# A change to a kernel

A Trainium2 kernel in raw Bass. Each change is traced through the code before it is run; then its result is given, and at the end why.

## The inputs

From the reference program:

~~~python
kernel_name = 'mk_decoder_postln_d1_seqx_r4_b64eb7'
~~~

The reference program's inputs, by name, type and shape:

~~~text
x: float32 [16, 256, 256]
ctx_1024: float32 [16, 256, 256]
L0_attn_w_qkv: float32 [768, 256]
L0_attn_w_out: float32 [256, 256]
L0_xattn_wq_w: float32 [256, 256]
L0_xattn_wq_b: float32 [256]
L0_xattn_wk_w: float32 [256, 256]
L0_xattn_wk_b: float32 [256]
L0_xattn_wv_w: float32 [256, 256]
L0_xattn_wv_b: float32 [256]
L0_ffn_router_prob: float32 [4, 512, 4]
L0_ffn_norm_w: float32 [256]
L0_ffn_norm_b: float32 [256]
L0_ffn_q_w: float32 [256, 256]
L0_ffn_q_b: float32 [256]
L0_ffn_k_w: float32 [256, 256]
L0_ffn_k_b: float32 [256]
L0_ffn_v_w: float32 [256, 256]
L0_ffn_v_b: float32 [256]
L0_ffn_o_w: float32 [256, 256]
L0_ffn_o_b: float32 [256]
~~~

## The kernel

This version passes the check below. Parts that the changes do not touch are left out, as marked.

~~~python
from contextlib import ExitStack
import concourse.bass as bass
from concourse import mybir
F32 = mybir.dt.float32
BF16 = mybir.dt.bfloat16
ALU = mybir.AluOpType
ACT = mybir.ActivationFunctionType
AX = mybir.AxisListType
NB, S, D = 16, 256, 256
P = 128
H1, D1 = 16, D // 16
H3, D3 = 8, D // 8
# ... lines 13 to 19 stand in the diff
Q3_USED = (256, 192, 128, 128, 64, 64, 64, 64)
ROWS3 = 4
T3_COLS = tuple(Q3_USED[u] + Q3_USED[ROWS3 + u] for u in range(ROWS3))
def rows3(u):
# ... lines 24 to 27 left out
LAG = {"P": 0, "A": 1, "B": 2, "C1": 2, "C": 3}
CONST_COLS = {}
_at = 0
for _name, _n in (("ident", 128), ("band", 128), ("causal", 128), ("bandT", 128),
                  ("pick1", H1), ("pick3", H3)):
# ... lines 33 to 35 left out
def build(nc, xT, x, ctxT, consts, w1_qkvT, w1_oT, w2_q, w2_k, w2_vT, b2, bv2, w3_qT, w3_kT, w3_vT,
          w3_oT, b3, bv3, bo3, out):
    with ExitStack() as ctx:
        def sb(name, shape, dt=F32):
            return ctx.enter_context(nc.sbuf_tensor(name, shape, dt))
        def psum(name, shape):
# ... lines 42 to 48 stand in the diff
        W3q, W3k, W3v, W3o = (sb(n, [P, 2, D]) for n in ("W3q", "W3k", "W3v", "W3o"))
        B2 = sb("B2", [P, 2, 2])
        W2qk, Bqk = sb("W2qk", [P, 2, D]), sb("Bqk", [P, 3])
        bk_wide, Wqbk = sb("bk_wide", [P, 2, P]), sb("Wqbk", [P, D])
# ... lines 53 to 56 left out
        CST = sb("CST", [P, CONST_W])
        ident = CST[:, CONST_COLS["ident"][0]:CONST_COLS["ident"][1]]
        identb = sb("identb", [P, P], BF16)
        MASKS = {"mask_q0": ("causal",) * 4, "mask_k0": ("bandT",) * 2}
        masks = {n: sb(n, [P, P * len(MASKS[n])], BF16) for n in MASKS}
# ... lines 62 to 64 left out
        XT = sb("XT", [P, 2, S])
        XR = sb("XR", [P, 2, D])
        parts1 = sb("parts1", [P, 2, 3, 2, S], BF16)
        rest1 = sb("rest1", [P, 2, 2 * S])
        V1 = sb("V1", [P, 2, 2, H1, 32])
        Q1, K1 = sb("Q1", [P, 2, H1, S], BF16), sb("K1", [P, 2, H1, S], BF16)
        nmax1 = sb("nmax1", [P, 2, H1])
        unused = sb("unused", [P, H1, S])
# ... lines 73 to 77 left out
        ON1 = sb("ON1", [P, 2, S // 32, 2, D1])
        OT1 = sb("OT1", [P, 2, S])
        Y1, X1 = sb("Y1", [P, 2, D]), sb("X1", [P, 2, D])
        CT = sb("CT", [P, 2, S])
# ... lines 82 to 97 left out
        rsum3 = sb("rsum3", [P, 2, S])
        OT3 = sb("OT3", [P, 2, S])
# ... lines 100 to 108 left out
        acc = psum("acc", [P, 2, 2, S])
        misc = psum("misc", [P, 2, 512])
        w1_in, w1v_in, consts_in, weights_in, weights3_in = (
            sem(n) for n in ("w1_in", "w1v_in", "consts_in", "weights_in", "weights3_in"))
        xT_in, x_in, ctxT_in = sem("xT_in"), sem("x_in"), sem("ctxT_in")
        q_out1, k_out1, stacks1_in = (sem(n) for n in ("q_out1", "k_out1", "stacks1_in"))
        out_stored = sem("out_stored")
        const_ready, pool_ready = sem("const_ready"), sem("pool_ready")
        proj1, scores1, mrows1, scoresT1, pv1, attn1 = (
            sem(n) for n in ("proj1", "scores1", "mrows1", "scoresT1", "pv1", "attn1"))
        proj2, attn2 = sem("proj2"), sem("attn2")
        proj3, scores3, mrows3, scoresT3, pv3, attn3 = (
            sem(n) for n in ("proj3", "scores3", "mrows3", "scoresT3", "pv3", "attn3"))
        high1, mid1, exp1 = sem("high1"), sem("mid1"), sem("exp1")
# ... lines 123 to 128 left out
        low1, y3_ready, select1, x1b_ready = (
            sem(n) for n in ("low1", "y3_ready", "select1", "x1b_ready"))
# ... lines 131 to 134 left out
        folded2, fold_ready2 = sem("folded2"), sem("fold_ready2")
        max3, msplit3, mcopy3, norm3, ln3 = (
            sem(n) for n in ("max3", "msplit3", "mcopy3", "norm3", "ln3"))
# ... lines 138 to 140 left out
        FILLS = {"A2_0": ("r0", "A", max1, N_SC1, N_SC1 - 1), "A2_1": ("r1", "A", max1, N_SC1, N_SC1),
                 "V2": ("m1", "B", v2_ready, 1, 1),
                 "X1T": ("m0", "B", act2, N_ACT2, 1), "QK2": ("m0", "B", act2, N_ACT2, 3),
                 "Pq": ("a0", "P", evac1, N_EV1, 1), "S2": ("m0", "B", act2, N_ACT2, 5),
                 "C2_0": ("r0", "C", max3, N_SC3, N_SC3), "C2_1": ("r1", "C", max3, N_SC3, N_SC3),
                 "Pk": ("a1", "P", evac1, N_EV1, 2), "PT2": ("m0", "B", pT2, 1, 1),
                 "Y2": ("m0", "B", ln2, N_LN2, 2), "mT1": ("r0", "A", mcopy1, 2, 1),
                 "mT3": ("r1", "C", mcopy3, 1, 1), "Pv": ("m1", "P", v1_ready, 1, 1),
                 "C3_0": ("r0", "C", exp3, N_T3, N_T3), "C3_1": ("r1", "C", exp3, N_T3, N_T3),
                 "A3_2": ("r1", "A", exp1, N_T1, N_T1), "Z": ("m0", "C1", xn_ready, 4, 4),
                 "C4": ("m0", "C", ln3, N_LN3, 4), "C1q": ("m1", "C1", qk3_ready, N_QK3, 2),
                 "C1k": ("r0", "C1", qk3_ready, N_QK3, 4), "A4": ("m0", "A", ln1, N_LN1, 2),
                 "C1v": ("m1", "C1", v3_plain, 1, 1)}
        BANKS = {"m0": misc[:, 0, :], "m1": misc[:, 1, :], "r0": row_ps[:, 0, :], "r1": row_ps[:, 1, :],
                 "a0": acc[:, 0].rearrange("p i q -> p (i q)"), "a1": acc[:, 1].rearrange("p i q -> p (i q)"),
# ... lines 156 to 159 left out
        def bank_of(fill):
            return BANKS[FILLS[fill][0]]
        def fixed(t):
# ... lines 163 to 168 stand in the diff
        def bank_free(pe, t, fill):
            order = list(FILLS)
            n = order.index(fill)
            same = [m for m in range(len(order)) if FILLS[order[m]][0] == FILLS[fill][0]]
            if not fixed(t):
# ... lines 174 to 177 left out
            for m in same:
                _, stage, s, per, after = FILLS[order[m]]
                seq = min(t - LAG[stage] - (0 if m < n else 1), NB - 1)
                if seq >= 0:
                    pe.wait_ge(s, seq * per + after)
        def steps(eng, run):
            for t in range(4):
                run(t, t % 2)
            with eng.Fori(4, NB - 3, 2) as t:
                run(t, 0)
                run(t + 1, 1)
            for t in range(NB - 2, NB + LAG["C"]):
                run(t, t % 2)
        def wait_weights(eng, t):
            if fixed(t) and t == 1:
                eng.wait_ge(weights_in, 16 * 6)
            if fixed(t) and t == 2:
                eng.wait_ge(weights3_in, 16 * 10)
        block = ctx.enter_context(nc.Block())
        @block.sync
        def _(sp):
            n = 0
            def load(dst, src, landed):
                sp.dma_start(dst, src).then_inc(landed, 16)
            def load_weights(pairs, landed):
                for dst, src in pairs:
                    load(dst[:], src.rearrange("(k p) o -> p k o", p=P), landed)
            w1 = w1_qkvT.rearrange("(k p) o -> p k o", p=P)
            load(W1[:, :, 0:2 * D], w1[:, :, 0:2 * D], w1_in)
            load(XT[:], xT[:, :, 0:S], xT_in)
            load(W1[:, :, 2 * D:3 * D], w1[:, :, 2 * D:3 * D], w1v_in)
            load(CST[:], consts, consts_in)
            load_weights(((W1o, w1_oT), (W2k, w2_k), (W2q, w2_q), (W2v, w2_vT)), weights_in)
            load(B2[:], b2, weights_in)
            load(B2v[:], bv2.partition_broadcast(P), weights_in)
            def load_weights3():
# ... lines 214 to 216 left out
                sp.wait_ge(pool_ready, 8)
                for r0, r1, tile, f0, f1 in NESTED_OUT:
                    load(B3o[r0:r1, tile, f0:f1], bo3[f0:f1].partition_broadcast(r1 - r0), weights3_in)
            def run(t, odd):
# ... lines 221 to 255 stand in the diff
            steps(sp, run)
            sp.wait_ge(out_stored, 16 * NB)
        @block.gpsimd
        def _(pool):
            nc.gpsimd.memset(V1[:], 1.0).then_inc(pool_ready, 1)
            for zeroed in (XN, OT3, nmax3, nmaxp3, B3o):
                nc.gpsimd.memset(zeroed[:], 0.0).then_inc(pool_ready, 1)
            nc.gpsimd.memset(ones32[:], 1.0).then_inc(pool_ready, 1)
            nc.gpsimd.memset(minus_half[:], -0.5).then_inc(pool_ready, 1)
            pool.wait_ge(pool_ready, 8)
            def select(t, g, block):
                a = t - LAG["A"]
# ... lines 268 to 277 left out
            def low_part(rest, parts, mid, low, i, n):
                pool.wait_ge(mid, n)
                nc.gpsimd.tensor_tensor(parts[:, i, 2, :, :].rearrange("p m t -> p (m t)"), rest[:, i, :],
                                        parts[:, i, 1, :, :].rearrange("p m t -> p (m t)"),
                                        ALU.subtract).then_inc(low, 1)
            def root(i, ready, n, seq, norms=1):
                pool.wait_ge(ready, n)
# ... lines 285 to 288 left out
                nc.gpsimd.tensor_tensor(shift[:, i:i + norms, :], rstd[:, i:i + norms, :],
                                        nmean[:, i:i + 1, :].broadcast_to([P, norms, 2]), ALU.mult)\
                    .then_inc(rstd_ready[i], 1)
            def run(t, odd):
                wait_weights(pool, t)
                p, a, b, c1, c = (t - LAG[x] for x in ("P", "A", "B", "C1", "C"))
                if on("B", t):
                    root(0, ln1, N_LN1 * b + N_LN1, b)
                    pool.wait_ge(x1_ready, 2 * b + 2)
                    nc.gpsimd.tensor_tensor(X1b[:], X1[:], B2v[:].unsqueeze(1).broadcast_to([P, 2, D]), ALU.add)\
                        .then_inc(x1b_ready, 1)
                if on("C", t):
                    pool.wait_ge(v3_plain, c + 1)
                    nc.gpsimd.tensor_tensor(V3[:], V3_plain[:], B3v[:].unsqueeze(1).broadcast_to([P, 2, D]), ALU.add)\
                        .then_inc(v3_ready, 1)
                if on("P", t):
                    for i in range(2):
                        low_part(rest1, parts1, mid1, low1, i, 2 * p + i + 1)
                if on("B", t):
                    root(1, ln2, N_LN2 * b + N_LN2, b, norms=2)
                for g in range(4):
                    for block in range(2):
                        if on("A", t):
                            select(t, g, block)
                if on("C", t):
                    root(3, ln3, N_LN3 * c + N_LN3, c)
                if on("C1", t):
                    pool.wait_ge(x2_ready, 2 * c1 + 2)
                    if on("C", t):
# ... lines 318 to 321 left out
        def _(act):
            def mid_part(rest, parts, evac, n, mid, i):
                act.wait_ge(evac, n)
                nc.scalar.activation(parts[:, i, 1, :, :].rearrange("p m t -> p (m t)"), rest[:, i, :],
                                     ACT.Copy).then_inc(mid, 1)
            def norm_end(i, y, dst, seq, ready, root=None):
                act.wait_ge(rstd_ready[i if root is None else root], 2 * seq + 2)
                for q in range(2):
                    nc.scalar.activation(dst[:, q, :], y[:, q, :], ACT.Identity, bias=shift[:, i, q:q + 1],
                                         scale=rstd[:, i, q:q + 1]).then_inc(ready, 1)
            def biased(dst, fill):
                for m in range(2):
                    nc.scalar.activation(dst[:, m, :], bank_of(fill)[:, m * S:m * S + S],
# ... lines 335 to 340 stand in the diff
                act.wait_ge(proj1, 3 * t + 3)
                if fixed(t):
                    act.wait_ge(pool_ready, 1)
                wait(act, pv1, 4 * (t - LAG["A"]))
                nc.scalar.activation(V1[:, odd].rearrange("p k h e -> p (k h) e")[:, :, 0:D1],
                                     bank_of("Pv").rearrange("p (m d) -> p m d", d=D1),
# ... lines 347 to 358 stand in the diff
                    act.wait_ge(proj2, 4 * b + 1)
                    nc.scalar.activation(V2[:].rearrange("p m f -> p (m f)"), bank_of("V2"),
                                         ACT.Copy).then_inc(v2_ready, 1)
                    act.wait_ge(proj2, 4 * b + 2)
                    nc.scalar.activation(X1T[:].rearrange("p m t -> p (m t)"), bank_of("X1T"),
                                         ACT.Copy).then_inc(act2, 1)
                    act.wait_ge(proj2, 4 * b + 3)
                    biased(QK2, "QK2")
                if on("P", t):
                    high_part(t, 0, "Pq")
                    mid_part(rest1, parts1, evac1, N_EV1 * t + 1, mid1, 0)
                if on("B", t):
                    act.wait_ge(max2, 4 * b + 4)
                    for q, (lo, hi) in enumerate(((0, 128), (128, 384))):
# ... lines 373 to 376 left out
                if on("P", t):
                    high_part(t, 1, "Pk")
                if on("B", t):
                    act.wait_ge(attn2, 2 * b + 1)
                    nc.scalar.activation(PT2[:].rearrange("p c k -> p (c k)"), bank_of("PT2")[:, 0:384],
                                         ACT.Copy).then_inc(pT2, 1)
                a, c = t - LAG["A"], t - LAG["C"]
                if on("P", t):
                    mid_part(rest1, parts1, evac1, N_EV1 * t + 2, mid1, 1)
                for k in range(2):
                    if on("C", t):
# ... lines 388 to 394 left out
                    if on("P", t) and k == 0:
                        copy_V1(t, odd)
                    if on("B", t) and k == 1:
                        norm_end(2, Y2, Z2, b, z2_ready, root=1)
                for j in range(N_T1):
                    if on("A", t):
                        act.wait_ge(scoresT1, N_T1 * a + j + 1)
                        if j == 0:
                            wait(act, pv1, 4 * a)
                        nc.scalar.activation(PT1[:, j // 3, j % 3, :], BANKS[COL_BANKS1[j % 3]], ACT.Exp,
# ... lines 405 to 414 left out
                if on("C", t):
                    wait(act, out_stored, 16 * c)
                    norm_end(3, Y3, OUT, c, out_ready)
                if on("C1", t):
# ... lines 419 to 424 stand in the diff
            dve.wait_ge(consts_in, 16)
            cst = lambda n, lo=0, hi=P: CST[lo:hi, CONST_COLS[n][0]:CONST_COLS[n][1]]
# ... lines 427 to 440 stand in the diff
            def norm_aggregate(i, s, n):
                dve.wait_ge(s, n + 2)
                nc.vector.memset(fence[:, N_SC1 + i:N_SC1 + i + 1], 0.0)
                for q in range(2):
                    nc.vector.bn_aggr(mv[:, i, q, :], stats[:, i, q, :]).then_inc(s, 1)
            def norm_moments(i, s, n):
                dve.wait_ge(s, n + 4)
                nc.vector.tensor_scalar(vare[:, i, :], mv[:, i, :, 1], EPS, None, ALU.add).then_inc(s, 1)
                nc.vector.tensor_scalar(nmean[:, i, :], mv[:, i, :, 0], -1.0, None, ALU.mult).then_inc(s, 1)
            def norm_moments_twice(i, s, n):
                dve.wait_ge(s, n + 4)
                var = mv[:, i, :, 1]
                nc.vector.tensor_scalar(vare[:, i, :], var, EPS, 0.25, ALU.add, ALU.mult).then_inc(s, 1)
                nc.vector.tensor_scalar(vare[:, i + 1, :], var, 1.0 + EPS, EPS * EPS, ALU.mult, ALU.add).then_inc(s, 1)
                nc.vector.tensor_scalar(nmean[:, i, :], mv[:, i, :, 0], -1.0, None, ALU.mult).then_inc(s, 1)
# ... lines 456 to 465 left out
            def maxima3_first(c, us):
                for u in us:
                    dve.wait_ge(scores3, N_SC3 * c + u + 1)
                    nc.vector.tensor_reduce(nmax3[:, 0].rearrange("p (m u) -> p m u", m=2)[:, :, u],
                                            BANKS[ROW_BANKS3[u]].rearrange("p (m k) -> p m k", m=2),
# ... lines 471 to 475 left out
            def split_max3(c):
                each = nmax3[:].unsqueeze(2).broadcast_to([P, 2, ROWS3, H3])
# ... lines 478 to 485 left out
            def copy_max(mrow, fill, ready, n, copied):
                dve.wait_ge(ready, n)
                nc.vector.tensor_copy(mrow[MROW:P, :], bank_of(fill)[MROW:P, :].bitcast(BF16)[:, 0:S])\
                    .then_inc(copied, 1)
            def spread_max(mrow, dst, heads, copied, n):
                dve.wait_ge(copied, n)
                nc.vector.tensor_copy(dst, mrow[MROW:P, :].unsqueeze(1).broadcast_to([32, heads, S]))\
                    .then_inc(copied, 1)
            def row_maxima(j, heads, dst, scores, n, done):
                dve.wait_ge(scores, n)
                nc.vector.tensor_reduce(dst, row_ps[:, j % 2, :].rearrange("p (h k) -> p h k", h=heads),
# ... lines 497 to 506 left out
            def rest1_of(t, i, fill):
                dve.wait_ge(high1, 2 * t + i + 1)
                nc.vector.tensor_tensor(rest1[:, i, :], bank_of(fill), parts1[:, i, 0, :, :].rearrange(
                    "p m t -> p (m t)"), ALU.subtract).then_inc(evac1, 1)
            def divide1(a, half):
                done = N_NORM1 * a + 4 * half
                dve.wait_ge(pv1, 4 * a + 2 * half + 2)
                nc.vector.transpose(OS1[:, half].rearrange("p w b e -> p (w b e)"),
                                    acc[:, half].rearrange("p w q -> p (w q)")).then_inc(norm1, 1)
                dve.wait_ge(norm1, done + 1)
                nc.vector.reciprocal(rsum1[:, half], OS1[:, half, :, :, D1]).then_inc(norm1, 1)
                dve.wait_ge(norm1, done + 2)
                nc.vector.tensor_tensor(ON1[:, half].rearrange("p b w d -> p w b d"), OS1[:, half, :, :, 0:D1],
                                        rsum1[:, half].unsqueeze(3).broadcast_to([P, 2, S // 32, D1]),
                                        ALU.mult).then_inc(norm1, 1)
# ... lines 522 to 537 stand in the diff
                for q in range(2):
                    nc.vector.tensor_tensor_reduce(unused[:, q, :], X1[:, q, :], Wqbk[:], 1.0, 0.0,
                                                   ALU.mult, ALU.add, rowsum2[:, q:q + 1]).then_inc(rows2, 1)
                dve.wait_ge(rows2, 4 * b + 2)
                nc.vector.tensor_scalar(row2[:], rowsum2[:], Bqk[:, 2:3], None, ALU.add).then_inc(rows2, 1)
                nc.vector.tensor_scalar(row2_16[:], rowsum2[:], Bqk[:, 2:3], 1.0 / 16.0, ALU.add, ALU.mult)\
# ... lines 544 to 554 stand in the diff
                    norm_stats(0, Y1, ln1)
                for j in range(N_SC1):
                    if on("A", t) and j < 4:
                        row_maxima(j, 4, nmax1[:, 0, 4 * j:4 * j + 4], scores1, N_SC1 * a + j + 1, max1)
                    elif on("A", t):
                        masked_maxima(j, nmax1, scores1, N_SC1 * a + j + 1)
                    if on("B", t) and j == 0:
                        norm_aggregate(0, ln1, N_LN1 * b + 2)
                    if on("B", t) and j == 1:
                        norm_moments(0, ln1, N_LN1 * b + 2)
                if on("A", t):
# ... lines 566 to 572 stand in the diff
                if on("B", t):
                    dve.wait_ge(proj2, 4 * b + 4)
                    for q, (lo, hi) in enumerate(((0, 128), (128, 384))):
# ... lines 576 to 581 left out
                    nc.vector.scalar_tensor_tensor(out=bias2[:], in0=nmaxr2[:], scalar=1.0 / 16.0, in1=row2_16[:],
                                                   op0=ALU.mult, op1=ALU.add).then_inc(max2, 1)
                if on("C", t):
                    maxima3_first(c, (2, 3))
                    maxima3_last(c)
                    split_max3(c)
                if on("A", t):
# ... lines 589 to 595 stand in the diff
                if on("B", t):
                    dve.wait_ge(act2, N_ACT2 * b + 5)
                    nc.vector.reciprocal(rsum2[:], sum2[:]).then_inc(rec2, 1)
# ... lines 599 to 601 left out
                    wait(dve, z2_ready, 2 * b)
                    wait(dve, x2_ready, 2 * b)
                    for q in range(2):
                        nc.vector.scalar_tensor_tensor(out=Y2[:, q, :], in0=bank_of("Y2")[:, q * D:q * D + D],
                                                       scalar=rsum2[:, q:q + 1], in1=X1b[:, q, :],
                                                       op0=ALU.mult, op1=ALU.add).then_inc(ln2, 1)
                    dve.wait_ge(ln2, N_LN2 * b + 2)
                    norm_stats(1, Y2, ln2)
# ... lines 610 to 622 stand in the diff
                    for r0, r1, tile, f0, f1 in NESTED_OUT:
                        nc.vector.tensor_tensor(Y3[r0:r1, tile, f0:f1], bank_of("C4")[r0:r1, tile * D + f0:tile * D + f1],
                                                Y3[r0:r1, tile, f0:f1], ALU.add).then_inc(ln3, 1)
                    dve.wait_ge(ln3, N_LN3 * c + 4)
                    norm(3, Y3, ln3, N_LN3 * c, 4)
                if on("A", t):
# ... lines 629 to 637 left out
        def _(pe):
# ... lines 639 to 644 left out
            def features_by_token(fill, w, xt, q, parts=range(2)):
                for k in parts:
# ... lines 647 to 655 left out
            def project(t, fill, ready, n, w, xt, i, done):
                if i == 0:
                    pe.wait_ge(ready, n)
                    bank_free(pe, t, fill)
                last = tokens_by_feature(fill, w, xt, i)
                if i == 3:
                    last.then_inc(done, 1)
# ... lines 663 to 678 left out
                mm(bank[:, 0:D], XN[:, 1, 0:P], W3v[:, 1, :], start=False, stop=True)
                mm(bank[:, D:2 * D], XN[:, 0, P:S], W3v[:, 0, :], start=True, stop=True).then_inc(proj3, 1)
            def A2_scores(t, j, q1, k1):
# ... lines 682 to 688 stand in the diff
                    bank_free(pe, t, ("A2_0", "A2_1")[j])
                if j < 4:
                    mm(bank, identb[:], masks["mask_q0"][:], start=True, stop=False)
                    for u in range(4):
                        h = 4 * j + u
                        last = mm(bank[:, u * P:u * P + P], q1[0:MROW, h, 0:P], k1[0:MROW, h, 0:P],
                                  start=False, stop=(u == 3))
                else:
                    for u in range(2):
                        h = 2 * (j - 4) + u
                        last = mm(bank[:, u * S:u * S + S], q1[0:MROW, h, P:S], k1[0:MROW, h, :],
                                  start=True, stop=True)
                last.then_inc(scores1, 1)
            def C2_first(t):
                c = t - LAG["C"]
# ... lines 704 to 706 left out
                if fixed(t):
                    wait(pe, exp1, N_T1 * (min(t - LAG["A"], NB)))
                else:
                    pe.wait_ge(exp1, N_T1 * (t - LAG["A"]))
                for m in range(2):
                    for u in range(ROWS3):
                        last = mm(BANKS[ROW_BANKS3[u]][:, m * S:m * S + S], Q3[rows3(u), m, 0:P], K3[rows3(u), m, :],
# ... lines 714 to 716 left out
            def C2_last(t):
                c = t - LAG["C"]
# ... lines 719 to 722 left out
            def turn_max(t, stage, fill, split, nmaxp, ready):
                bank_free(pe, t, fill)
                pe.wait_ge(split, 2 * (t - LAG[stage]) + 2)
                rows = bank_of(fill)[MROW:P, :].bitcast(BF16)
                for q in range(2):
                    last = nc.tensor.transpose(rows[:, q * P:q * P + P], nmaxp[:, q, :], identb[:])
                last.then_inc(ready, 1)
            def turn_max3(t):
                bank_free(pe, t, "mT3")
                pe.wait_ge(msplit3, 2 * (t - LAG["C"]) + 2)
                rows = bank_of("mT3").bitcast(BF16)
# ... lines 734 to 737 left out
            def turn_X1(t):
                pe.wait_ge(x1_ready, 2 * (t - LAG["B"]) + 2)
                bank_free(pe, t, "X1T")
                turn("X1T", X1).then_inc(proj2, 1)
            def S2(t):
# ... lines 743 to 753 left out
                last.then_inc(proj2, 1)
            def V2_projection(t, i):
                if i == 0:
                    pe.wait_ge(ctxT_in, 16 * (t - LAG["B"]) + 16)
                    bank_free(pe, t, "V2")
                last = features_by_token("V2", W2v, CT, i // 2, (i % 2,))
                if i == 3:
                    last.then_inc(proj2, 1)
# ... lines 762 to 794 left out
            def C3_products(t, k):
                c = t - LAG["C"]
                if k == 0:
                    pe.wait_ge(v3_ready, c + 1)
                    if fixed(t):
                        pe.wait_ge(evac1, N_EV1 * min(t + 1, NB))
                        pe.wait_ge(norm1, N_NORM1 * min(t - LAG["A"], NB))
                        wait(pe, norm3, 8 * c)
                    else:
                        pe.wait_ge(evac1, N_EV1 * t + N_EV1)
                        pe.wait_ge(norm1, N_NORM1 * (t - LAG["A"]))
# ... lines 806 to 815 left out
                if k == 1:
                    last.then_inc(pv3, 1)
            def A3_scores(t, g, f, q1, k1):
# ... lines 819 to 826 left out
                else:
                    if not fixed(t) or t >= LAG["C"]:
                        pe.wait_ge(exp3, N_T3 * (t - LAG["C"]) + 4 + f)
                    if fixed(a):
                        wait(pe, exp1, N_T1 * a)
# ... lines 832 to 839 left out
                else:
                    for u in range(4):
                        h = 4 * g + u
                        last = mm(bank[:, u * P:u * P + P], k1[:, h, P:S], q1[:, h, P:S], start=True, stop=True)
                last.then_inc(scoresT1, 1)
            def A3_products(t, g, v1):
                a = t - LAG["A"]
                p = PT1[:, g, :, :]
                even = g % 2 == 0
                bank = acc[:, g // 2, g % 2, :]
                if g == 0:
                    pe.wait_ge(v1_ready, a + 1)
                    if fixed(t):
                        wait(pe, norm1, N_NORM1 * a)
                        pe.wait_ge(evac1, N_EV1 * min(t + 1, NB))
                if even and (not fixed(t) or t >= LAG["C"]):
                    pe.wait_ge(norm3, 8 * (t - LAG["C"]) + (6 if g == 0 else 8))
                pe.wait_ge(select1, N_SEL1 * a + 2 * g + 1)
                for u in range(4):
                    mm(bank[32 * u:32 * u + 32, :], v1[:, 0, 4 * g + u, :],
# ... lines 860 to 862 left out
                for u in range(4):
                    last = mm(bank[32 * u:32 * u + 32, P:S], v1[:, 1, 4 * g + u, :],
                              p[:, 2, u * P:u * P + P], start=False, stop=not even, skip_group_check=True)
                last.then_inc(pv1, 1)
            def P_v(t, i):
                if i == 0:
                    if fixed(t) and t == 0:
                        pe.wait_ge(w1v_in, 16)
                    bank_free(pe, t, "Pv")
                last = features_by_token("Pv", W1[:, :, 2 * D:3 * D], XT, i // 2, (i % 2,))
                if i == 3:
                    last.then_inc(proj1, 1)
            def A4(t, half):
                pe.wait_ge(norm1, N_NORM1 * (t - LAG["A"]) + (4, 8)[half])
                if half == 0:
                    bank_free(pe, t, "A4")
                for q in range(2):
                    last = mm(bank_of("A4")[:, q * D:q * D + D], OT1[:, half, q * P:q * P + P], W1o[:, half, :],
                              start=(half == 0 and q == 0), stop=(half == 1), skip_group_check=True)
                if half == 1:
                    last.then_inc(attn1, 1)
            def C4(t):
                pe.wait_ge(norm3, 8 * (t - LAG["C"]) + 8)
                bank_free(pe, t, "C4")
                bank = bank_of("C4")
                mm(bank[:, 0:D], OT3[:, 0, 0:P], W3o[:, 0, :], start=True, stop=False)
# ... lines 889 to 894 stand in the diff
                for m in range(2):
                    for k in range(2):
                        mm(wide[:, m * D:m * D + D], W2q[:, k, m * P:m * P + P], W2k[:, k, :], start=(k == 0), stop=(k == 1))
                for k in range(2):
                    mm(thin[:, 0:D], bk_wide[:, k, :], W2q[:, k, :], start=(k == 0), stop=(k == 1))
                for m in range(2):
                    for k in range(2):
                        mm(thin[:, D + m:D + m + 1], W2k[:, k, m * P:m * P + P], B2[:, 0, k:k + 1],
                           start=(k == 0), stop=(k == 1))
                for k in range(2):
                    last = mm(thin[:, D + 2:D + 3], bk_wide[:, k, :], B2[:, 0, k:k + 1], start=(k == 0), stop=(k == 1))
# ... lines 906 to 927 stand in the diff
                def scores(g, f):
                    if on("A", t):
                        A3_scores(t, g, f, q1, k1)
                def products(g):
                    if on("A", t):
                        A3_products(t, g, v1)
                for j in range(N_SC1):
                    if on("A", t):
                        A2_scores(t, j, q1, k1)
                    if j in (1, 2):
                        Pq(j - 1)
# ... lines 939 to 942 left out
                    if j == 7:
                        Pq(2)
                        Pq(3)
                    if j >= 8:
                        Q2_(j - 8)
                Pk(0)
                Pk(1)
                if on("C", t):
# ... lines 951 to 953 left out
                Pk(2)
                Pk(3)
                if on("C", t):
                    C2_last(t)
                Pv(0)
                Pv(1)
                if on("B", t):
                    turn_P2(t)
                if on("A", t):
                    turn_max(t, "A", "mT1", msplit1, nmaxp1, mrows1)
                if on("C", t):
# ... lines 965 to 967 left out
                if on("C", t):
                    C3_scores(t, 0)
                Pv(2)
                Pv(3)
                if on("C", t):
# ... lines 973 to 976 left out
                if on("C", t):
# ... lines 978 to 988 left out
                if on("C", t):
# ... lines 990 to 999 left out
                    C1_qk(t, "C1k", W3k)
                if on("A", t):
                    A4(t, 0)
# ... lines 1003 to 1008 stand in the diff
    import numpy as np
    c = np.zeros((P, CONST_W), np.float32)
    def put(name, a, rows=slice(None)):
        c[rows, CONST_COLS[name][0]:CONST_COLS[name][1]] = a
    i, j = np.arange(P)[:, None], np.arange(P)[None, :]
    causal = np.where(j <= i, 0.0, NEG)
    band = np.where((j > i) | (j < PREFIX), 0.0, NEG)
    put("ident", np.eye(P))
    put("causal", causal)
    put("band", band)
    put("bandT", band.T)
    for name, heads in (("pick1", H1), ("pick3", H3)):
        pick = np.zeros((32, heads))
        for h in range(heads):
            pick[[h, heads + h], h] = 1.0
        put(name, np.tile(pick, (P // 32, 1)))
    return c
def kernel(**inputs):
    import numpy as np
    import concourse.bacc as bacc
    from concourse.bass_utils import run_bass_kernel_spmd
    g = {k: np.asarray(v) for k, v in inputs.items()}
    nc = bacc.Bacc("TRN2", target_bir_lowering=False, num_devices=1)
    def by_feature(a):
        return a.reshape(NB * S, 2, P).transpose(2, 1, 0)
    def by_token(a):
        return a.reshape(NB * 2, P, D).transpose(1, 0, 2)
# ... lines 1036 to 1045 stand in the diff
        "w3_oT": g["L0_ffn_o_w"].T,
        "b3": halves(g["L0_ffn_norm_w"], g["L0_ffn_norm_b"], g["L0_ffn_q_b"], g["L0_ffn_k_b"]),
        "bv3": g["L0_ffn_v_b"], "bo3": g["L0_ffn_o_b"],
    }
    arrays = {k: np.ascontiguousarray(v) for k, v in arrays.items()}
    args = [nc.dram_tensor(f"in_{k}", v.shape, mybir.dt.from_np(v.dtype), kind="ExternalInput").ap()
            for k, v in arrays.items()]
    out = nc.dram_tensor("out", (P, NB * 2, D), F32, kind="ExternalOutput").ap()
    build(nc, *args, out)
    r = run_bass_kernel_spmd(nc, [{f"in_{k}": v for k, v in arrays.items()}], core_ids=[0])
    got = np.asarray(r.results[0]["out"])
    return got.transpose(1, 0, 2).reshape(NB, S, D)
~~~

## The check

Each version is built for the chip and then run in the instruction-level simulator with its race detector on. The run must end, and the outputs must be finite and agree with the reference within bounds. A version can fail by a data race, a semaphore race, a deadlock, NaN or inf, wrong values, a read of memory that it has not written, or a refusal by the build. The simulator fills memory that was never written with NaN and refuses most reads of bytes that still belong to an earlier tile.

## Change 1, to the kernel above

~~~diff
--- before.py
+++ after.py
@@ -13,7 +13,7 @@
 PREFIX = 16
 EPS = 1e-5
 NEG = -1.0e30
-Q1_PARTS, K1_PARTS = (0, 0, 1, 1, 0, 2), (0, 1, 0, 1, 2, 0)
+STACK_ROWS = (((0, 3, 1), (3, 5, 1), (5, 6, 1)), ((1, 6, 2), (2, 5, 2), (0, 1, 1)))
 MROW = 96
 NESTED = ((128, 0, 0, 128), (64, 0, 128, 192), (32, 0, 192, 256), (128, 1, 0, 64))
 NESTED_OUT = ((0, 128, 0, 0, 128), (0, 64, 0, 128, 256), (0, 64, 1, 0, 64), (64, 128, 1, 0, 32))
@@ -42,7 +42,7 @@
             return ctx.enter_context(nc.psum_tensor(name, shape, F32))
         def sem(name):
             return ctx.enter_context(nc.semaphore(name))
-        parts1_dram = nc.dram_tensor("parts1_dram", [6, D, S], BF16, kind="Internal").ap()
+        stacks1_dram = nc.dram_tensor("stacks1_dram", [2, 6, D, S], BF16, kind="Internal").ap()
         W1 = sb("W1", [P, 2, 3 * D])
         W1o = sb("W1o", [P, 2, D])
         W2q, W2k, W2v = sb("W2q", [P, 2, D]), sb("W2k", [P, 2, D]), sb("W2v", [P, 2, D])
@@ -163,6 +163,8 @@
             return type(t) is int
         def on(stage, t):
             return not fixed(t) or 0 <= t - LAG[stage] < NB
+        def early(t):
+            return fixed(t) and t == 1
         def wait(eng, s, n):
             if not fixed(n) or n > 0:
                 eng.wait_ge(s, n)
@@ -221,35 +223,49 @@
                 p, a, c = (t - LAG[x] for x in ("P", "A", "C"))
                 def count(n):
                     return n if fixed(n) else sp.snap(n)
-                def bounce_out(scratch, parts, i, wrote):
-                    sp.dma_start(scratch[3 * i:3 * i + 3].rearrange("s (m p) t -> p s m t", p=P),
-                                 parts[:, i, :, :, :]).then_inc(wrote, 16)
-                def stack(dst, scratch, which, width, landed):
-                    for r, part in enumerate(which):
-                        sp.dma_start(dst[width * r:width * r + width, :, :], scratch[part].rearrange(
-                            "(h d) t -> d h t", d=width)).then_inc(landed, 16)
+                def bounce_out(i, part, ready, n, wrote):
+                    first, end, step = STACK_ROWS[i][part]
+                    copies = len(range(first, end, step))
+                    sp.wait_ge(ready, n)
+                    sp.dma_start(stacks1_dram[i, first:end:step].rearrange("s (p m) t -> p s (m t)", p=P),
+                                 parts1[:, i, part:part + 1, :, :].rearrange("p s m t -> p s (m t)")
+                                 .broadcast_to([P, copies, 2 * S])).then_inc(wrote, 16)
+                def stack(dst, i, wrote):
+                    sp.wait_ge(wrote, count(48 * p + 48))
+                    sp.dma_start(dst[0:MROW].rearrange("p h t -> p (h t)"), stacks1_dram[i].rearrange(
+                        "s (d h) t -> (s d) (h t)", d=D1)).then_inc(stacks1_in, 16)
+                def next_input():
+                    if on("A", t):
+                        wait(sp, proj2, count(4 * a))
+                    sp.wait_ge(proj1, count(3 * p + 3))
+                    sp.dma_start(XT[:], xT[:, :, bass.ds(count(p * S + S), S)]).then_inc(xT_in, 16)
+                    if on("A", t):
+                        sp.dma_start(CT[:], ctxT[:, :, bass.ds(count(a * S), S)]).then_inc(ctxT_in, 16)
                 if on("A", t):
                     wait(sp, ln1, count((a - 1) * N_LN1 + 2))
                     sp.dma_start(XR[:], x[:, bass.ds(count(a * 2), 2), :]).then_inc(x_in, 16)
                 if on("P", t):
-                    wait(sp, stacks1_in, count(192 * p))
-                    sp.wait_ge(low1, count(2 * p + 1))
-                    bounce_out(parts1_dram, parts1, 0, q_out1)
-                    sp.wait_ge(q_out1, count(16 * p + 16))
-                    stack(Q1[:, odd], parts1_dram, Q1_PARTS, D1, stacks1_in)
-                    sp.wait_ge(low1, count(2 * p + 2))
-                    bounce_out(parts1_dram, parts1, 1, k_out1)
-                    sp.wait_ge(k_out1, count(16 * p + 16))
-                    stack(K1[:, odd], parts1_dram, [3 + x for x in K1_PARTS], D1, stacks1_in)
+                    wait(sp, stacks1_in, count(32 * p))
+                    bounce_out(0, 0, high1, count(2 * p + 1), q_out1)
+                    bounce_out(0, 1, mid1, count(2 * p + 1), q_out1)
+                    bounce_out(0, 2, low1, count(2 * p + 1), q_out1)
+                    if not fixed(t) or t > 0:
+                        stack(Q1[:, odd], 0, q_out1)
+                    bounce_out(1, 0, high1, count(2 * p + 2), k_out1)
+                    if fixed(t) and t == 0:
+                        next_input()
+                    bounce_out(1, 1, mid1, count(2 * p + 2), k_out1)
+                    bounce_out(1, 2, low1, count(2 * p + 2), k_out1)
+                    if fixed(t) and t == 0:
+                        stack(Q1[:, odd], 0, q_out1)
+                    elif not fixed(t) or t + 1 < NB:
+                        next_input()
+                    stack(K1[:, odd], 1, k_out1)
+                if fixed(t) and t + 1 >= NB and on("A", t):
+                    sp.wait_ge(proj2, 4 * a)
+                    sp.dma_start(CT[:], ctxT[:, :, a * S:a * S + S]).then_inc(ctxT_in, 16)
                 if fixed(t) and t == 0:
                     load_weights3()
-                if on("A", t):
-                    wait(sp, proj2, count(4 * a))
-                if not fixed(t) or t + 1 < NB:
-                    sp.wait_ge(proj1, count(3 * p + 3))
-                    sp.dma_start(XT[:], xT[:, :, bass.ds(count(p * S + S), S)]).then_inc(xT_in, 16)
-                if on("A", t):
-                    sp.dma_start(CT[:], ctxT[:, :, bass.ds(count(a * S), S)]).then_inc(ctxT_in, 16)
                 if on("C", t):
                     sp.wait_ge(out_ready, count(2 * c + 2))
                     sp.dma_start(out[:, bass.ds(count(c * 2), 2), :], OUT[:]).then_inc(out_stored, 16)
@@ -335,6 +351,7 @@
                                          ACT.Identity, bias=Bqk[:, m:m + 1]).then_inc(act2, 1)
             def high_part(t, i, fill):
                 act.wait_ge(proj1, 3 * t + 1 + i)
+                wait(act, (q_out1, k_out1)[i], 48 * t)
                 nc.scalar.activation(parts1[:, i, 0, :, :].rearrange("p m t -> p (m t)"), bank_of(fill),
                                      ACT.Copy).then_inc(high1, 1)
             def copy_V1(t, odd):
@@ -347,12 +364,6 @@
                                      ACT.Copy).then_inc(v1_ready, 1)
             def run(t, odd):
                 wait_weights(act, t)
-                if fixed(t) and t == 1:
-                    act.wait_ge(folded2, 1)
-                    nc.scalar.activation(W2qk[:].rearrange("p m j -> p (m j)"), BANKS["m0"], ACT.Copy)\
-                        .then_inc(fold_ready2, 1)
-                    nc.scalar.activation(Wqbk[:], BANKS["m1"][:, 0:D], ACT.Copy).then_inc(fold_ready2, 1)
-                    nc.scalar.activation(Bqk[:], BANKS["m1"][:, D:D + 3], ACT.Copy).then_inc(fold_ready2, 1)
                 b = t - LAG["B"]
                 if on("B", t):
                     norm_end(0, Y1, X1, b, x1_ready)
@@ -419,6 +430,14 @@
                     act.wait_ge(proj3, 4 * c1 + 4)
                     nc.scalar.activation(V3_plain[:].rearrange("p m f -> p (m f)"), bank_of("C1v"),
                                          ACT.Copy).then_inc(v3_plain, 1)
+                if fixed(t) and t == 0:
+                    fold2()
+            def fold2():
+                act.wait_ge(folded2, 1)
+                nc.scalar.activation(W2qk[:].rearrange("p m j -> p (m j)"), BANKS["m0"], ACT.Copy)\
+                    .then_inc(fold_ready2, 1)
+                nc.scalar.activation(Wqbk[:], BANKS["m1"][:, 0:D], ACT.Copy).then_inc(fold_ready2, 1)
+                nc.scalar.activation(Bqk[:], BANKS["m1"][:, D:D + 3], ACT.Copy).then_inc(fold_ready2, 1)
             steps(act, run)
         @block.vector
         def _(dve):
@@ -427,14 +446,15 @@
             def prepare_constants():
                 nc.vector.tensor_copy(bk_wide[:], B2[:, 1, :].unsqueeze(2).broadcast_to([P, 2, P])).then_inc(const_ready, 1)
                 nc.vector.tensor_copy(identb[:], ident).then_inc(const_ready, 1)
+                for n, blocks in MASKS.items():
+                    for i, block_mask in enumerate(blocks):
+                        nc.vector.tensor_copy(masks[n][:, i * P:i * P + P], cst(block_mask)).then_inc(const_ready, 1)
+                dve.wait_ge(low1, 2)
                 for i in range(2):
                     nc.vector.tensor_copy(K1[MROW:P, i, :, :], cst("pick1", MROW, P).unsqueeze(2).broadcast_to([32, H1, S]))\
                         .then_inc(const_ready, 1)
                 nc.vector.tensor_copy(pick3[:], cst("pick3").unsqueeze(2).broadcast_to([P, H3, P]))\
                     .then_inc(const_ready, 1)
-                for n, blocks in MASKS.items():
-                    for i, block_mask in enumerate(blocks):
-                        nc.vector.tensor_copy(masks[n][:, i * P:i * P + P], cst(block_mask)).then_inc(const_ready, 1)
             def norm_stats(i, y, s):
                 for q in range(2):
                     nc.vector.bn_stats(stats[:, i, q, :], y[:, q, :]).then_inc(s, 1)
@@ -522,16 +542,16 @@
                 dve.wait_ge(norm1, done + 3)
                 nc.vector.transpose(OT1[:, half, :], ON1[:, half].rearrange("p b w d -> p (b w d)"))\
                     .then_inc(norm1, 1)
-            def divide3(c):
-                dve.wait_ge(pv3, c + 1)
-                for half, n in ((0, 0), (1, 6)):
-                    places = [x for x in NESTED if x[1] == half]
-                    for rows, k, t0, t1 in places:
-                        nc.vector.reciprocal(rsum3[0:rows, k, t0:t1], acc[0:rows, k, 1, t0:t1]).then_inc(norm3, 1)
-                    dve.wait_ge(norm3, 8 * c + n + len(places))
-                    for rows, k, t0, t1 in places:
-                        nc.vector.tensor_tensor(OT3[0:rows, k, t0:t1], acc[0:rows, k, 0, t0:t1],
-                                                rsum3[0:rows, k, t0:t1], ALU.mult).then_inc(norm3, 1)
+            def divide3(c, half):
+                if half == 0:
+                    dve.wait_ge(pv3, c + 1)
+                places = [x for x in NESTED if x[1] == half]
+                for rows, k, t0, t1 in places:
+                    nc.vector.reciprocal(rsum3[0:rows, k, t0:t1], acc[0:rows, k, 1, t0:t1]).then_inc(norm3, 1)
+                dve.wait_ge(norm3, 8 * c + (0, 6)[half] + len(places))
+                for rows, k, t0, t1 in places:
+                    nc.vector.tensor_tensor(OT3[0:rows, k, t0:t1], acc[0:rows, k, 0, t0:t1],
+                                            rsum3[0:rows, k, t0:t1], ALU.mult).then_inc(norm3, 1)
             def query_rows(b):
                 dve.wait_ge(x1_ready, 2 * b + 2)
                 nc.vector.memset(fence[:, N_SC1 + 2:N_SC1 + 3], 0.0)
@@ -544,11 +564,13 @@
                     .then_inc(rows2, 1)
             def run(t, odd):
                 wait_weights(dve, t)
+                if fixed(t) and t == 2:
+                    dve.wait_ge(fold_ready2, 3)
                 if fixed(t) and t == 1:
                     dve.wait_ge(pool_ready, 8)
                     prepare_constants()
-                if fixed(t) and t == 2:
-                    dve.wait_ge(fold_ready2, 3)
+                    rest1_of(t, 0, "Pq")
+                    rest1_of(t, 1, "Pk")
                 a, b, c1, c = (t - LAG[x] for x in ("A", "B", "C1", "C"))
                 if on("B", t):
                     dve.wait_ge(ln1, N_LN1 * b + 2)
@@ -566,7 +588,7 @@
                     split_max(nmax1, nmaxp1, H1, max1, N_SC1 * a + N_SC1, msplit1, 2 * a)
                 if on("B", t):
                     query_rows(b)
-                if on("P", t):
+                if on("P", t) and not early(t):
                     rest1_of(t, 0, "Pq")
                 if on("C", t):
                     maxima3_first(c, (0, 1))
@@ -589,7 +611,7 @@
                     copy_max(mrow1, "mT1", mrows1, a + 1, mcopy1)
                 if on("C", t):
                     copy_max3(c)
-                if on("P", t):
+                if on("P", t) and not early(t):
                     rest1_of(t, 1, "Pk")
                 if on("A", t):
                     spread_max(mrow1, Q1[MROW:P, 1 - odd, :, :], H1, mcopy1, 2 * a + 1)
@@ -610,13 +632,15 @@
                     norm_aggregate(1, ln2, N_LN2 * b + 2)
                     norm_moments_twice(1, ln2, N_LN2 * b + 2)
                 if on("C", t):
-                    divide3(c)
+                    divide3(c, 0)
                 if on("C1", t):
                     dve.wait_ge(proj3, 4 * c1 + 1)
                     for rows, k, t0, t1 in NESTED:
                         nc.vector.tensor_scalar(XN[0:rows, k, t0:t1], bank_of("Z")[0:rows, k * S + t0:k * S + t1],
                                                 B3[0:rows, 0, k:k + 1], B3[0:rows, 1, k:k + 1],
                                                 ALU.mult, ALU.add).then_inc(xn_ready, 1)
+                if on("C", t):
+                    divide3(c, 1)
                 if on("C", t):
                     dve.wait_ge(attn3, c + 1)
                     dve.wait_ge(y3_ready, c + 1)
@@ -682,7 +706,7 @@
                 a = t - LAG["A"]
                 bank = row_ps[:, j % 2, :]
                 if j == 0:
-                    pe.wait_ge(stacks1_in, 192 * a + 192)
+                    pe.wait_ge(stacks1_in, 32 * a + 32)
                 if j >= 2:
                     pe.wait_ge(max1, N_SC1 * a + j - 1)
                 else:
@@ -889,6 +913,7 @@
                 mm(bank[:, 0:D], OT3[:, 1, 0:P], W3o[:, 1, :], start=False, stop=True)
                 mm(bank[:, D:D + P], OT3[:, 0, P:S], W3o[:, 0, 0:P], start=True, stop=True).then_inc(attn3, 1)
             def fold2():
+                pe.wait_ge(weights_in, 16 * 6)
                 pe.wait_ge(const_ready, 1)
                 pe.wait_ge(v1_ready, 1)
                 wide, thin = BANKS["m0"], BANKS["m1"]
@@ -906,22 +931,24 @@
                 last.then_inc(folded2, 1)
             def run(t, odd):
                 b = t - LAG["B"]
+                q1, k1, v1 = Q1[:, 1 - odd], K1[:, 1 - odd], V1[:, 1 - odd]
+                def Pq(i, first=False):
+                    if on("P", t) and early(t) == first:
+                        project(t, "Pq", xT_in, 16 * t + 16, W1[:, :, 0:D], XT, i, proj1)
+                def Pk(i, first=False):
+                    if on("P", t) and early(t) == first:
+                        project(t, "Pk", xT_in, 16 * t + 16, W1[:, :, D:2 * D], XT, i, proj1)
+                def Pv(i, first=False):
+                    if on("P", t) and early(t) == first:
+                        P_v(t, i)
+                if early(t):
+                    pe.wait_ge(fold_ready2, 3)
+                    for projection in (Pq, Pk, Pv):
+                        for i in range(4):
+                            projection(i, first=True)
+                    pe.wait_ge(const_ready, 11)
+                    pe.wait_ge(pool_ready, 8)
                 wait_weights(pe, t)
-                if fixed(t) and t == 1:
-                    fold2()
-                    pe.wait_ge(const_ready, 11)
-                    pe.wait_ge(fold_ready2, 3)
-                    pe.wait_ge(pool_ready, 8)
-                q1, k1, v1 = Q1[:, 1 - odd], K1[:, 1 - odd], V1[:, 1 - odd]
-                def Pq(i):
-                    if on("P", t):
-                        project(t, "Pq", xT_in, 16 * t + 16, W1[:, :, 0:D], XT, i, proj1)
-                def Pk(i):
-                    if on("P", t):
-                        project(t, "Pk", xT_in, 16 * t + 16, W1[:, :, D:2 * D], XT, i, proj1)
-                def Pv(i):
-                    if on("P", t):
-                        P_v(t, i)
                 def Q2_(i):
                     if on("B", t):
                         project(t, "QK2", act2, N_ACT2 * b + 1, W2qk, X1T, i, proj2)
@@ -1003,6 +1030,8 @@
                     A4(t, 1)
                 if on("C1", t):
                     C1_v(t)
+                if fixed(t) and t == 0:
+                    fold2()
             pe.wait_ge(w1_in, 16)
             steps(pe, run)
 def layer_constants():
@@ -1036,10 +1065,13 @@
     def halves(*vs):
         return np.stack([v.reshape(2, P) for v in vs]).transpose(2, 0, 1)
     w_out = g["L0_attn_w_out"].T.reshape(2, 2, 4, D1, D).transpose(0, 2, 1, 3, 4).reshape(D, D)
+    qkv = g["L0_attn_w_qkv"].reshape(3, D, D)
+    dim_major = qkv[0:2].reshape(2, H1, D1, D).transpose(0, 2, 1, 3).reshape(2, P, 2, D).transpose(0, 2, 1, 3).reshape(2, D, D)
+    w_qkv = np.concatenate([dim_major, qkv[2:3]]).reshape(3 * D, D)
     arrays = {
         "xT": by_feature(g["x"]), "x": by_token(g["x"]), "ctxT": by_feature(g["ctx_1024"]),
         "consts": layer_constants(),
-        "w1_qkvT": g["L0_attn_w_qkv"].T, "w1_oT": w_out,
+        "w1_qkvT": w_qkv.T, "w1_oT": w_out,
         "w2_q": g["L0_xattn_wq_w"], "w2_k": g["L0_xattn_wk_w"], "w2_vT": g["L0_xattn_wv_w"].T,
         "b2": halves(g["L0_xattn_wq_b"], g["L0_xattn_wk_b"]), "bv2": g["L0_xattn_wv_b"],
         "w3_qT": g["L0_ffn_q_w"].T, "w3_kT": g["L0_ffn_k_w"].T, "w3_vT": g["L0_ffn_v_w"].T,
~~~

### Trace

1. Hunks in order.
- `STACK_ROWS` replaces `Q1_PARTS, K1_PARTS`.
- `stacks1_dram [2,6,D,S]` replaces `parts1_dram [6,D,S]`.
- `early(t)` is added.
- SP `run`: three bounces per operand (`q_out1`/`k_out1` +48 per step), one stack per operand (`stacks1_in` +32 per step), and XT/CT loads moved into `next_input`.
- ACT: `high_part` gains a wait on `q_out1`/`k_out1`; the fold copies move to the end of t=0.
- DVE: constants reordered with `low1 >= 2`; `rest1_of` early at t=1; `divide3` split in halves; `fold_ready2` wait reordered.
- PE: `stacks1_in` count 32; `fold2` at the end of t=0 with a `weights_in` wait; projections early at t=1.
- Host: `w_qkv` made dim-major for q and k.

2. Stack rows. Q: part 0 goes to range(0,3) = 0,1,2; part 1 to 3,4; part 2 to 5, so the rows are (0,0,0,1,1,2). K: part 0 to range(1,6,2) = 1,3,5; part 1 to range(2,5,2) = 2,4; part 2 to 0, so (2,0,1,0,1,0). Pairs are (0,2),(0,0),(0,1),(1,0),(1,1),(2,0). The old pairs were (0,0),(0,1),(1,0),(1,1),(0,2),(2,0). The same six pairs appear in both, and each operand's three writes cover six disjoint slots.

3. Feature order. The SBUF source is partition p, then (m t). DRAM `"s (p m) t -> p s (m t)"` puts feature row 2p+m. The stack reads `"s (d h) t -> (s d) (h t)"`, so row r = d*16+h. Head h, dim d must therefore be row 16d+h = 2p+m, and projection column m*128+p must hold the weight of (d,h) with 16d+h = 2p+m. Host: `(2,H1,D1,D)` transposed to (2,D1,H1,D) has row 16d+h; reshaped `(2,P,2,D)` its index is 2p+m; transposed to (2,2,P,D) row m*128+p holds 2p+m. This matches. V stays unpermuted. The host source layout `reshape(3, D, D)` is the head-major order the old `"(h d) t -> d h t"` used.

4. Is the DMA shape legal? Source: `parts1[:, i, part:part+1]` is [P,1,2,S], rearranged to [P,1,512] and broadcast to [P,copies,512] with step 0. A source may repeat, as the Trainium skill's DMA page says. `(m t)` merges because m has step S and t step 1. On DRAM, (p m) t gives p step 2S, m step S, t step 1, so (m t) merges to 512 contiguous. `first:end:step` = 1:6:2 is 3 copies, 2:5:2 is 2. For the stack, (s d): s step D*S, d step 16*S; D = 16 d's × 16, so it merges to 96 rows of step 16S; (h t) merges to 4096. The destination is `dst[0:MROW]`, 96 partitions of [H1,S]. `Q1[:, odd]` with a Python int gives [P,H1,S]. Sizes agree.

5. Semaphores for SP bounces. Three DMAs add 48 per step to `q_out1`; the wait `48*p+48` asks for the whole sum. Could a later increment meet it? The next step's first `q_out1` bounce is issued after this step's stack wait on the same queue, so no. `stacks1_in`: Q and K stacks both increment; the waits are 32p on SP and 32a+32 on PE, both full totals. The next Q stack is issued only after SP waits 32(p+1). At t=0 the Q stack comes later, still before the K stack. Totals hold.

6. Does DRAM reuse race? Step p bounces into `stacks1_dram` after `wait(sp, stacks1_in, 32*p)`, covering reads by both stacks. RAW: each stack waits 48p+48. At t=0 the Q stack with `q_out1 >= 48` stands.

7. Does `parts1` reuse race? Part 0 is overwritten by ACT `high_part(t,i)`, which now waits `48*t` on `q_out1`/`k_out1`. `mid_part` writes part 1 after `evac1` of this step, which follows `high1` of this step, thus after the wait. `low_part` follows `mid1`. Other reads: `rest1_of` of the previous step reads parts[:, i, 0], `low_part` of the previous step reads parts[:, i, 1], and bounce part 2 waited `low1`; that chain leads through `q_out1`/`k_out1` to ACT. Inside the Fori, `48*t` is a loop expression and `wait` handles non-fixed values. The SP `count()` snaps; ACT passes `48*t` unsnapped as `4 * (t - LAG["A"])` was.

8. `rest1` overwritten at early t=1: `rest1_of` waits `high1 >= 2t+i+1`, preceded by the 48-wait, hence after `low1`, the reader of `rest1`. mid reads of `rest1` precede `low1`. Closed.

9. Q1/K1 destination reuse, dst `Q1[:, odd]`. The Q stack at step p writes the buffer used by sequence p-2, whose readers run on PE at step t=p-1 (A stage of p-2). Old code: SP waited `low1` of 2p+1 before writing. New: `q_out1 48p+48` includes `low1 >= 2p+1`, so at least that order holds. `low1` at step p comes from `evac1`, after Pq of step p on PE, behind step p-1's A3 scores; but proj1 completion after earlier matmuls follows, since MATMULs complete in program order. For early t=1, sequence 0 has no predecessor in that buffer. At t=2, buffer 0: sequence 0 was read by PE at t=1, Pq(2) follows. Fine. For K the same.

10. Spread writes: DVE at step t writes `Q1[MROW:P, 1-odd]`, rows 96–127, while the stack writes rows 0–95 of the other half; `MROW` rows are disjoint. K1[MROW:P] is written by constants for both halves i at t=1, also disjoint from `dst[0:MROW]`. The partitions do not overlap.

11. The t=1 order on DVE: `wait_weights` (96), `pool_ready`, `prepare_constants` with `low1 >= 2`. At t=0 the low parts of sequence 0 come from DVE `rest1_of` at t=0 in the normal place, then ACT mid, Pool low. Each finishes without t=1 work. Const count: 2 + 6 masks + 2 K1 + 1 pick3 = 11, matching PE's `const_ready >= 11`.

12. Deadlock test. PE end of t=0: `fold2` waits `weights_in 96`, `const_ready 1`, `v1_ready 1`. DVE t=1 `bk_wide` raises const_ready before `low1`. ACT: `copy_V1` at t=0 raises `v1_ready`, needing proj1 3 and `pool_ready 1`. ACT `fold2` waits `folded2`, then `fold_ready2` 3. ACT `fold2` is defined inside the act body after `run`, before `steps`; name resolves. PE early t=1: waits `fold_ready2 3`, then Pq: `xT_in 32` and bank free.

13. `next_input` at t=0: SP after K bounce part 0 waits `proj1 >= 3`. Pv at t=0 needs `w1v_in` and `bank_free`. SP is not needed by these, since earlier loads include W1v. But SP's preamble loads are issued before. `load_weights3` comes after the stack at t=0; its `pool_ready 8` is independent. At t=0 stage A is off, so no CT load there. XT is reloaded after proj1 = 3, all readers done.

14. Early bank waits. Pq fill a0: `same` includes Pq and whichever other fills name a0; seq for itself = t-1 = 0, `evac1 >= 1`. Pk: `evac1 >= 2`. Pv on m1: C1v, C1q, V2 have negative seq at t=1; itself v1_ready ≥ 1. So Pv of sequence 1 is written into m1 after `fold_ready2` 3 (which frees m0 and m1). On ACT, Pv at t=1 is copied at `copy_V1`: `wait(act, pv1, 0)` none. V1 half 1; fine. A3_products at t=1 write acc; they wait `evac1 >= N_EV1*min(t+1,NB)` = 4 when N_EV1 is 2 per step. DVE supplies evac1 early. Good.

15. PE order at t=1: `proj1` reaches 6 after early projections. ACT t=1 `high_part(1,0)` waits `proj1 >= 4` and `q_out1 >= 48`. SP issued q bounces at t=0. Then DVE `rest1_of(1,0)` waits `high1 >= 3`, and `rest1_of(1,1)` waits `high1 >= 4`, before any A work on DVE. Does ACT reach Pk's `high_part` without DVE's A work? At t=1 stages B and C are off; ACT runs high 0, mid 0 (evac1 3), high 1 (`k_out1 >= 48`), mid 1, copy_V1, then scoresT. No cycle. ACT's `wait_weights` is 96 at t=1, loaded already.

16. Does SP at t=1 stall others? SP: XR load waits `ln1` with a-1 = -1, skipped if the count is negative: (-1)*N_LN1+2 is not above 0 for N_LN1 = 8. Bounces wait high1/mid1/low1, all supplied. Then `next_input`: `proj1 >= 6`; CT load waits proj2 ≥ 0, skipped. CT for a=0 is loaded for use in stage B at t=2. In general `next_input` at t waits `proj2 >= 4a` where a=t-1: that is B's sequence a-1, processed at t. It now sits between the Q stack/K bounces and the K stack. Does proj2 4(t-1) at PE step t depend on K of step t? K stack feeds step t+1; PE B work in step t ends before that. proj2's final increment is S2 or Q2, inside step t. V2_projection reads CT in B, waiting `ctxT_in 16*b+16` with b=t-2, loaded at t-1. No cycle; `proj1 3p+3` likewise in PE step t.

17. Tail: for t = NB-1, P on, `next_input` is skipped by `t+1 < NB`; `t+1 >= NB and on("A")` loads CT. At t=NB, A on with a = NB-1: CT loaded, total NB loads. At t=0 none; t=1..NB covers a=0..NB-1. XT loads t=0..NB-2. Both counts fit.

18. `divide3` split: the order is half 0, XN writes, half 1. NESTED half 0 has three entries, half 1 one: norm3 goes 3+3, then 1+1 = 8. Wait points 8c+3, 8c+7 match. Could XN's `proj3 4c1+1` block half 1? PE issues Z in C1; whether Z sits after C4 (waits norm3 8c+8) or after A3_products g=2 (which waits `norm3 ... 8`) decides a cycle. In the old order, Z's XN came after all of divide3. Z's fill is m0, placed before C4 in FILLS, and after A3_2; bank use order is Z before C4. The position relative to A3_products g=2 lies in left-out lines 973–999. Z reads Z2 from ACT `norm_end(2)`, placed before ACT's scoresT loop, so its inputs do not depend on norm3. FILLS lists Z directly after A3_2 scores, before C4; the exact call is unseen.

19. PSUM bank conflict: half 1 reads acc[:,1] later, while A3_products g=0/1 write acc[:,0] after norm3 6, and g=2/3 acc[:,1] after 8. The waits separate them. Z in m0 is another bank.

20. Host-dependent DVE item: the `fold_ready2` wait at t=2 precedes any B use of Wqbk. Fold PSUM m0/m1 versus t=0 use: m1 held Pv, freed by `v1_ready 1`; m0 unused at t=0.

21. Weighing: no printed line fails. The riskiest access is the reuse of `parts1[:, i, 0]`, closed by `wait(act, (q_out1, k_out1)[i], 48 * t)`; the remaining doubt is Z's unseen place against half 1. The forecast is a pass.

Verdict before the run: it passes the check (chance of passing: 77 in 100).

### Result

The version passed the check.

## Why change 1 passed

A near version deadlocked:

~~~text
DeadlockException: Deadlock detected!
simulate(): machine quiescent with 58 timeline(s) still parked — deadlock:
  core 0 I-1776: parked on SemWait { wait: SyncWait { sync_type: semaphore, id: 118, ant_name: Some("pv1"), wait_mode: sem_ge_imm, wait_value: Some(2), wait_reg: None }, receive_overhead_ns: 7 }
  core 0 I-3397: parked on SemWait { wait: SyncWait { sync_type: semaphore, id: 130, ant_name: Some("exp1"), wait_mode: sem_ge_imm, wait_value: Some(1), wait_reg: None }, receive_overhead_ns: 29 }
[cut]
~~~

From that version to this one (the hunks that bear on the fault; 5 others are left out):

~~~diff
--- before.py
+++ after.py
@@ -563,9 +565,9 @@
             def run(t, odd):
                 wait_weights(dve, t)
+                if fixed(t) and t == 2:
+                    dve.wait_ge(fold_ready2, 3)
                 if fixed(t) and t == 1:
                     dve.wait_ge(pool_ready, 8)
                     prepare_constants()
-                if fixed(t) and t == 2:
-                    dve.wait_ge(fold_ready2, 3)
                     rest1_of(t, 0, "Pq")
                     rest1_of(t, 1, "Pk")
~~~

The weakest place is step t=1, where the two usual `rest1_of` calls are skipped by `not early(t)`. Their replacements must run in the `t == 1` branch. This version puts `rest1_of(t, 0, "Pq")` and `rest1_of(t, 1, "Pk")` directly after `prepare_constants()`, giving `evac1` 3 and 4.

In the near version the line `if fixed(t) and t == 2:` stands between them, so by indentation both calls belong to t=2 and none runs at t=1. `evac1` stays at 2. ACT's `mid_part` needs 3 and precedes its Exp activations; PE's `A3_products` needs `N_EV1 * min(t + 1, NB)`, which is 4 with two increments per step. The message fits: `pv1` at 2 is `divide1` for a=0, half 0, and `exp1` never reaches 1. Which engine holds the `exp1` wait is not shown.

The place of `fold2` at the end of t=0 guards something else: run at t=1 after the early Pv, it could write `m1` before `copy_V1` read it. With `v1_ready` already 1, its wait would not protect that bank. Where the near version ran `fold2` is not printed.

The rule comes from the code: an engine waits in program order for increments that its own step must supply.

On a chip. No chip run of this version is shown, and a pass in the simulator leaves that open.

The trace in hindsight. The forecast was right. Steps 14 and 15 decided it: `evac1` reaches 3 and 4 at t=1 before DVE's A work, and ACT's waits for 3 and PE's for 4 are met.

Step 9 has a slip: "For early t=1, sequence 0 has no predecessor in that buffer". At t=1 the stack writes sequence 1 into half 1; that is the sequence without a predecessor.

Step 18 left the place of Z open because its call is left out; the pass settles that it does not deadlock in the simulator. Step 16's "S2 or Q2" as the last `proj2` increment is S2 by the printed waits, since ACT copies QK2 at `4 * b + 3`; where S2 is called is not printed. Step 21 named `parts1` reuse as riskiest, whereas the near version broke at the early `rest1_of` calls.

To carry over. When work is moved out of its usual place for one fixed step, check that the replacement calls sit in the branch for exactly the step that the skip condition excludes, and count the semaphore they feed at that step.
